# AdaLN-modulated linear attention, top-2 mixture-of-experts layer and feed-forward block

A Trainium2 kernel in raw Bass, and a series of changes to it. Each change is traced through the code, then its result is given.

The kernel runs three phases, each engine with its own program and every order between engines set by counting semaphores. The attention phase pipelines 16 sequences of 256 tokens over 21 steps. It ends by scattering token payloads, from gpsimd, into 8 expert regions of 640 slots in HBM. The expert phase takes the 8 experts in turn with two-slot buffers such as `xs`, `slot_tok` and `ys`, and adds the results into `acc_d` by accumulating indirect DMA. The last phase takes 8 groups of 512 tokens through a residual, a normalisation, a modulated feed-forward pair of matmuls and a store, again with two slots chosen by `q`.

## The inputs

The reference program's inputs, by name, type and shape:

~~~text
L0_attn_x: float32 [16, 256, 128]
L0_attn_norm1_scale: float32 [128]
L0_attn_norm2_scale: float32 [128]
L0_attn_Wq: float32 [128, 128]
L0_attn_bq: float32 [128]
L0_attn_Wk: float32 [128, 128]
L0_attn_bk: float32 [128]
L0_attn_Wv: float32 [128, 128]
L0_attn_bv: float32 [128]
L0_attn_Wg: float32 [128, 128]
L0_attn_bg: float32 [128]
L0_attn_Wo: float32 [128, 128]
L0_attn_bo: float32 [128]
L0_attn_router_W: float32 [128, 8]
L0_attn_router_b: float32 [8]
L0_attn_W1: float32 [8, 128, 512]
L0_attn_b1: float32 [8, 512]
L0_attn_W2: float32 [8, 512, 128]
L0_attn_b2: float32 [8, 128]
L0_ffn_w1: float32 [128, 512]
L0_ffn_b1: float32 [512]
L0_ffn_w2: float32 [512, 128]
L0_ffn_b2: float32 [128]
L0_c: float32 [16, 128]
L0_wmod: float32 [128, 768]
~~~

## The kernel

This version passes the check below. Parts that the changes do not touch are left out, as marked.

~~~python
from contextlib import ExitStack
import numpy as np
import concourse.bass as bass
from concourse import mybir
F32 = mybir.dt.float32
BF16 = mybir.dt.bfloat16
U32 = mybir.dt.uint32
ALU = mybir.AluOpType
ACT = mybir.ActivationFunctionType
AX = mybir.AxisListType
P = 128
BATCH, SEQ, C = 16, 256, 128
TOKENS = BATCH * SEQ
TILES = TOKENS // P
TPB = SEQ // P
HEADS = 16
DK = C // HEADS
CHUNK = 64
CHUNKS = SEQ // CHUNK
SW = C + HEADS
EXPERTS, TOPK = 8, 2
CAPACITY = int(1.25 * TOKENS / EXPERTS)
HID = 512
HB = HID // P
ST = CAPACITY // P
SLOTS = EXPERTS * CAPACITY
ID, G1, G2, E1, E2, PAY = C, C + 1, C + 2, C + 3, C + 4, C + 5
PAIR = 2 * TPB
IN_LOOP = -1
STEPS = BATCH + 5
ROUTE = 17
FAR = 1.0e5
NSUP = BATCH // 2
SUPT = 2 * TPB
SPLIT = 384
PARTS = ((0, SPLIT), (SPLIT, CAPACITY))
K_IDENT, K_TRI, K_KTAB, K_QTAB = 0, 128, 256, 768
K_MASK = 1280
K_IOTA = K_MASK + SW
K_BASE = K_IOTA + EXPERTS
K_TOK = K_BASE + EXPERTS
K_SEL = K_TOK + PAIR
K_ALL = K_SEL + 3
V_S1, V_S2, V_FB1 = 0, 1, 2
V_B1 = V_FB1 + HB
V_ALL = V_B1 + EXPERTS * HB
B_KVG = 0
B_Q = 3 * C
B_O = B_Q + 2 * C
B_R = B_O + C
B_ALL = B_R + EXPERTS
QUARTER = [slice(TILES // 4 * i, TILES // 4 * (i + 1)) for i in range(4)]
SA, CA, GA, SB, CB, GB = (slice(C * i, C * i + C) for i in range(6))
def constants():
# ... lines 55 to 60 left out
    cos = np.tile(np.concatenate([np.cos(ang), np.cos(ang)], 1), (1, HEADS))
    sin = np.tile(np.concatenate([-np.sin(ang), np.sin(ang)], 1), (1, HEADS))
# ... lines 63 to 74 left out
def adaln_moe(nc, x_d, c_d, wmod_d, wkvg_d, wq_d, wo_d, wr_d, w1_d, w2_d, f1_d, f2_d,
              vec_d, b2_d, bias_d, const_d, empty_d, out_d):
    mod_d = nc.dram_tensor("mod_rows", [BATCH, 6 * C], F32).ap()
    slot_d = nc.dram_tensor("slots", [SLOTS, PAY], F32).ap()
    acc_d = nc.dram_tensor("acc", [TOKENS + CAPACITY, C], F32).ap()
    with ExitStack() as ctx:
        def sb(name, shape, dt=F32):
            return ctx.enter_context(nc.sbuf_tensor(name, shape, dt))
        def sem(name):
            return ctx.enter_context(nc.semaphore(name))
        def sems(name, n=2):
            return [sem(f"{name}{i}") for i in range(n)]
        ps = ctx.enter_context(nc.psum_tensor("ps", [P, 8, 512], F32))
# ... lines 88 to 184 left out
        slot_id = sb("slot_id", [P, 2, ST])
        slot_tok = [sb(f"slot_tok{i}", [P, ST], U32) for i in range(2)]
        ac = sb("ac", [P, 2, SUPT, C])
        ga_rows = sb("ga_rows", [P, BATCH, C])
        gb_rows = sb("gb_rows", [P, BATCH, C])
        x2 = sb("x2", [P, 2, SUPT, C])
        stat2 = sb("stat2", [P, SUPT, 6])
        mv2 = sb("mv2", [P, SUPT, 2])
        var2 = sb("var2", [P, SUPT])
        rstd2 = sb("rstd2", [P, 2, SUPT])
        nmr2 = sb("nmr2", [P, 2, SUPT])
        spare = sb("spare", [P, 2])
        xh2 = sb("xh2", [P, SUPT, C])
        modc = sb("modc", [P, 2, 2, 2])
        hT = sb("hT", [P, 2, SUPT * P])
        hid2 = sb("hid2", [P, 2, HB, SUPT * P])
        y2 = sb("y2", [P, SUPT, C])
        res = sb("res", [P, 2, SUPT, C])
        ld_const, ld_c, ld_wmod, ld_bias, ld_vec, ld_empty = (sem(f"ld_{n}") for n in ("const", "c", "wmod", "bias", "vec", "empty"))
        ld_ident, ld_sel, bias_first, rows_mm, rows_ok = (sem(n) for n in ("ld_ident", "ld_sel", "bias_first", "rows_mm", "rows_ok"))
        ld_x = sems("ld_x", 4)
        ld_kvg, ld_q, ld_o, ld_r, ld_ffn = (sem(f"ld_{n}") for n in ("kvg", "q", "o", "r", "ffn"))
# ... lines 207 to 225 left out
        ld_w1, ld_w2, ld_slots = sems("ld_w1"), sems("ld_w2"), sems("ld_slots")
        (x_tr, xeT_ok, up_mm, gelu_ok, down_mm, yb_ok, ys_ok, gate_step, slot_gate_ok, slot_id_ok, slot_tok_ok, expert_ok, added) = (
            sem(n) for n in ("x_tr", "xeT_ok", "up_mm", "gelu_ok", "down_mm", "yb_ok", "ys_ok", "gate_step",
                             "slot_gate_ok", "slot_id_ok", "slot_tok_ok", "expert_ok", "added"))
        ld_b2, ld_gains, scatter_go = sem("ld_b2"), sem("ld_gains"), sem("scatter_go")
        ld_ac, st_out = sems("ld_ac"), sems("st_out")
        (ga_step, x2_ok, stat2_ok, mv2_ok, var2_ok, rstd2_ok, xh2_ok, modc_ok, x2_tr, hT_ok, up2_mm, gelu2_ok, down2_mm,
         y2_ok, y2_gated, res_ok, spare_ok) = (
            sem(n) for n in ("ga_step", "x2_ok", "stat2_ok", "mv2_ok", "var2_ok", "rstd2_ok", "xh2_ok", "modc_ok", "x2_tr",
                             "hT_ok", "up2_mm", "gelu2_ok", "down2_mm", "y2_ok", "y2_gated", "res_ok", "spare_ok"))
        bcol_ok, x2_kept, tri_ok, nmr2_ok = sem("bcol_ok"), sem("x2_kept"), sem("tri_ok"), sem("nmr2_ok")
        rowf_ok, slot_ok = sem("rowf_ok"), sem("slot_ok")
        scattered = sems("scattered", 4)
        block = ctx.enter_context(nc.Block())
        kk_ps = ps[:, 0, 0:TPB * C].rearrange("p (t n) -> p t n", t=TPB)
        vg_ps = ps[:, 1, :].rearrange("p (t n) -> p t n", t=TPB)
        q_ps = ps[:, 2, :]
        hnT_ps = ps[:, 3, 0:SEQ]
        tr_ps = ps[:, 3, SEQ:2 * SEQ]
        kv_ps = ps[:, 4:6, :]
        num_ps = ps[:, 6, 0:TPB * SW].rearrange("p (t n) -> p t n", t=TPB)
# ... lines 247 to 249 left out
        def wait(eng, s, n):
            if not isinstance(n, int) or n > 0:
                eng.wait_ge(s, n)
        def attention_phase(eng, step):
            for s in range(7):
                step(s, s // 2, s % 4, s)
            with eng.Fori(1, 3, 1) as turn:
                for i in range(1, 5):
                    step(turn * 4 + 2 + i, turn * 2 + 1 + i // 2, (i + 2) % 4, IN_LOOP)
            for s in range(BATCH - 1, STEPS):
                step(s, s // 2, s % 4, s)
        def by_twos(eng, step):
            for e in range(2):
                step(e, e, e)
            with eng.Fori(1, 3, 1) as turn:
                for q in range(2):
                    step(turn * 2 + q, q, IN_LOOP)
            for e in range(6, 8):
                step(e, e - 6, e)
        def live(key, lag):
            return key == IN_LOOP or 0 <= key - lag < BATCH
        @block.sync
        def _(sp):
            def load_x(i):
                n = TILES // 4
                sp.dma_start(x[:, n * i:n * i + n, :],
                             x_d[n * i * P:n * (i + 1) * P, :].rearrange("(t p) c -> p t c", p=P)).then_inc(ld_x[i], 16)
            def load_rows(b, j):
                wait(sp, h_ok, b - 1)
                sp.dma_start(rows[:, j % 2, :], mod_d[bass.ds(b, 1), 0:2 * C].to_broadcast([P, 2 * C])).then_inc(ld_rows[j % 2], 16)
# ... lines 280 to 283 left out
            sp.dma_start(konst[0:3, K_SEL:K_ALL], const_d[0:3, K_SEL:K_ALL]).then_inc(ld_sel, 16)
            sp.dma_start(bias[:, :], bias_d[0:1, :].to_broadcast([3, B_ALL])).then_inc(ld_bias, 16)
            sp.dma_start(vec[:, :], vec_d).then_inc(ld_vec, 16)
            sp.dma_start(konst[:, K_TRI:K_SEL], const_d[:, K_TRI:K_SEL]).then_inc(ld_const, 16)
# ... lines 288 to 298 left out
            def load_w1(e, q):
                wait(sp, up_mm, 8 * (e - 1))
                sp.dma_start(w1[:, q, :], w1_d[bass.ds(e, 1), :, :].rearrange("a k n -> k (a n)")).then_inc(ld_w1[q], 16)
            def load_w2(e, q):
                wait(sp, down_mm, 2 * (e - 1))
                sp.dma_start(w2[:, q, :, :], w2_d[bass.ds(e, 1), :, :].rearrange("a (b p) c -> p (a b) c", p=P)).then_inc(ld_w2[q], 16)
            def empty_slots():
                sp.wait_ge(ld_empty, 16)
                for e in range(EXPERTS):
                    sp.dma_start(slot_d[e * CAPACITY:(e + 1) * CAPACITY, :].rearrange("(t p) c -> p t c", p=P),
                                 empty[:, :, :]).then_inc(st_empty, 16)
                sp.dma_start(acc_d[TOKENS:TOKENS + CAPACITY, :].rearrange("(t p) c -> p t c", p=P),
                             empty[:, :, 0:C]).then_inc(st_dummy, 16)
            def step(s, half, j, key):
                if live(key, 0) and key not in (0, 1):
                    load_rows(s, j)
                if key == 3:
                    empty_slots()
                    for e in range(2):
                        load_w1(e, e)
                        load_w2(e, e)
                    sp.dma_start(b2_rows[:, :, :], b2_d.unsqueeze(0).to_broadcast([P, EXPERTS + 1, C])).then_inc(ld_b2, 16)
                    sp.dma_start(ga_rows[:, :, :], mod_d[:, GA].unsqueeze(0).to_broadcast([P, BATCH, C])).then_inc(ld_gains, 16)
                    sp.dma_start(gb_rows[:, :, :], mod_d[:, GB].unsqueeze(0).to_broadcast([P, BATCH, C])).then_inc(ld_gains, 16)
                    sp.dma_start(f1[:, :], f1_d).then_inc(ld_ffn, 16)
                    sp.dma_start(f2[:, :, :], f2_d.rearrange("(b p) c -> p b c", p=P)).then_inc(ld_ffn, 16)
                if live(key, 3):
                    sp.wait_ge(x1_ok, s - 2)
                    sp.dma_start(acc_d[bass.ds((s - 3) * SEQ, SEQ), :].rearrange("(t p) c -> p t c", p=P),
                                 x1[:, (j + 1) % 2, :, :]).then_inc(st_x1[(j + 1) % 2], 16)
            attention_phase(sp, step)
            for i in range(2):
                sp.wait_ge(st_x1[i], 16 * (BATCH // 2))
            for i in range(4):
                sp.wait_ge(scattered[i], 64 * (BATCH // 4))
            sp.wait_ge(st_dummy, 16)
            def expert_step(e, q, key):
                wait(sp, x_tr, 2 * (e - 1))
                wait(sp, slot_id_ok, e - 1)
                wait(sp, gate_step, 2 * (e - 1))
                sp.dma_start(xs[q][:, :, :], slot_d[bass.ds(e * CAPACITY, CAPACITY), :].rearrange("(t p) c -> p t c", p=P))\
                  .then_inc(ld_slots[q], 16)
                if key not in (0, 1):
                    load_w1(e, q)
                    load_w2(e, q)
            by_twos(sp, expert_step)
            sp.wait_ge(added, 16 * ST * EXPERTS)
            def group_step(g, q, key):
                wait(sp, ga_step, g - 1)
                sp.dma_start(ac[:, q, :, :], acc_d[bass.ds(g * (SUPT * P), SUPT * P), :].rearrange("(t p) c -> p t c", p=P))\
                  .then_inc(ld_ac[q], 16)
            by_twos(sp, group_step)
            for i in range(2):
                sp.wait_ge(st_out[i], 16 * NSUP // 2)
        @block.gpsimd
        def _(pool):
            pool.memset(power[:, :], -0.5).then_inc(setup_pool, 1)
            pool.memset(ones3[:, :], 1.0).then_inc(setup_pool, 1)
            pool.memset(ones[:, :], 1.0).then_inc(setup_pool, 1)
# ... lines 358 to 363 left out
            def norm_scale(i):
                pool.wait_ge(stat_ok, i + 1)
                pool.tensor_tensor(rstd[:, QUARTER[i]], var[:, QUARTER[i]], power[:, QUARTER[i]], ALU.pow).then_inc(rstd_ok, 1)
            norm_scale(0)
            def scatter(j, i):
                q, t, k = (j + 3) % 4 // 2, TPB * ((j + 3) % 2) + i // 2, i % 2
                pool.indirect_dma_start(
                    slot_d[:, :], bass.IndirectOffsetOnAxis(row_u[q][:, t, k:k + 1], 0),
                    pay[q][:, t, :], None,
                    bounds_check=SLOTS - 1, oob_is_err=False).then_inc(scattered[(j + 3) % 4], 16)
            def by_halves(k):
                return k.rearrange("p t (h u d) -> p (t h) u d", u=2, d=DK // 2)
            def step(s, half, j, key):
                if key == 5:
                    pool.wait_ge(st_empty, 16 * EXPERTS)
                if live(key, 0):
                    pool.wait_ge(ms1_ok, s + 1)
                    pool.tensor_tensor(r1[:, j % 2, :], ms1[:, j % 2, :], power[:, 0:TPB], ALU.pow).then_inc(r1_ok, 1)
                if live(key, 5) and j % 2 == 1:
                    pool.wait_ge(row_ok, half - 1)
                    pool.wait_ge(gates_ok, 3 * (half - 1))
                    pool.wait_ge(xf_ok, s - 3)
                    pool.tensor_tensor(tok[:, :], tok[:, :], pair_tokens[:, :], ALU.add).then_inc(tok_ok, 1)
                if live(key, 5):
                    scatter(j, 0)
                if live(key, 1):
                    pool.wait_ge(qab_ok, s)
                    wait(pool, qrel_ok, s - 1)
                    pool.tensor_tensor(qa[:, :], qab[:, 0:SEQ], qab[:, SEQ:2 * SEQ], ALU.add).then_inc(qa_ok, 1)
                if live(key, 5):
                    scatter(j, 1)
                    scatter(j, 2)
                if live(key, 2):
                    pool.wait_ge(ms2_ok, s - 1)
                    pool.tensor_tensor(r2[:, j % 2, :], ms2[:, j % 2, :], power[:, 0:TPB], ALU.pow).then_inc(r2_ok, 1)
                if live(key, 0):
                    pool.wait_ge(kab_ok, s + 1)
                    wait(pool, krel_ok, s)
                    pool.tensor_tensor(by_halves(ka[:, :, :]), by_halves(kab[:, 0, :, :]),
                                       by_halves(kab[:, 1, :, :])[:, :, ::-1, :], ALU.add).then_inc(ka_ok, 1)
                if key in (0, 1, 2):
                    norm_scale(key + 1)
                if live(key, 5):
                    scatter(j, 3)
            attention_phase(pool, step)
            def expert_step(e, q, key):
                pool.wait_ge(slot_tok_ok, e + 1)
                wait(pool, added, 16 * ST * e)
                by_parts = key in (EXPERTS - 2, EXPERTS - 1)
                pool.wait_ge(ys_ok, 2 * e + (1 if by_parts else 2))
                wait(pool, scatter_go, e)
                pool.tensor_tensor(spare[:, 1:2], power[:, 0:1], power[:, 0:1], ALU.mult).then_inc(scatter_go, 1)
                for t in range(ST):
                    if by_parts and t * P == SPLIT:
                        pool.wait_ge(ys_ok, 2 * e + 2)
                    pool.indirect_dma_start(acc_d[:, :], bass.IndirectOffsetOnAxis(slot_tok[q][:, t:t + 1], 0),
                                            ys[q][:, t, :], None, compute_op=ALU.add).then_inc(added, 16)
            by_twos(pool, expert_step)
            def group_step(g, q, key):
                pool.wait_ge(var2_ok, g + 1)
                wait(pool, xh2_ok, g - 1)
                pool.tensor_tensor(rstd2[:, q, :], var2[:, :], power[:, 0:SUPT], ALU.pow).then_inc(rstd2_ok, 1)
            by_twos(pool, group_step)
        @block.scalar
        def _(act):
            act.wait_ge(ld_c, 16)
            act.activation(cond_t[:, :], cond[:, :], ACT.Tanh, scale=0.5).then_inc(tanh_c, 1)
            act.wait_ge(ld_bias, 16)
            act.wait_ge(ld_sel, 16)
            act.activation(bpart[:, 0, :], bias[:, :], ACT.Copy).then_inc(bias_first, 1)
            act.wait_ge(bias_first, 1)
            act.activation(bsum[:, :], bpart[:, 0, :], ACT.Copy, scale=konst[0:3, K_SEL:K_SEL + 1]).then_inc(bias_first, 1)
            act.wait_ge(nmr_ok, 1)
            act.wait_ge(ld_vec, 16)
            def step(s, half, j, key):
                q = j % 2
                if live(key, 2):
                    act.wait_ge(qa_ok, s - 1)
                    wait(act, qphi_ok, s - 2)
                    act.activation(qrel[:, :], qa[:, :], ACT.Relu).then_inc(qrel_ok, 1)
                if live(key, 3):
                    act.wait_ge(x1_ok, s - 2)
# ... lines 446 to 468 left out
                if live(key, 1):
                    act.wait_ge(ka_ok, s)
                    wait(act, kphi_ok, s - 1)
                    act.activation(kexp[:, :, :], ka[:, :, :], ACT.Exp).then_inc(kexp_ok, 1)
                if live(key, 0):
                    act.wait_ge(h_ok, s + 1)
# ... lines 475 to 480 left out
                if live(key, 1):
                    act.activation(krel[:, :, :], ka[:, :, :], ACT.Relu).then_inc(krel_ok, 1)
                if live(key, 3):
                    act.wait_ge(xf_tr, s - 2)
                    wait(act, logit_mm, s - 3)
                    act.activation(xfT[:, :], tr_ps, ACT.Copy, scale=vec[:, V_S2:V_S2 + 1]).then_inc(xfT_ok, 1)
                if live(key, 1):
                    act.wait_ge(vg_mm, s)
# ... lines 489 to 500 left out
                if live(key, 1):
                    wait(act, gnum_ok, s - 2)
                    act.activation(gate[:, 1 - q, :, :], vg_ps[:, :, C:2 * C], ACT.Tanh, scale=0.5).then_inc(g_ok, 1)
                if live(key, 0):
                    act.wait_ge(hn_tr, s + 1)
                    wait(act, q_mm, s - 1)
                    act.activation(hnT[:, q, :], hnT_ps, ACT.Copy, scale=vec[:, V_S1:V_S1 + 1]).then_inc(hnT_ok, 1)
                if q == 0 and live(key, 4):
                    act.wait_ge(ldiff_ok, half - 1)
                    act.activation(lexp[:, :], ldiff[:, :], ACT.Exp).then_inc(lexp_ok, 1)
                if live(key, 1):
                    act.wait_ge(qa_ok, s)
                    wait(act, qphi_ok, s - 1)
                    act.activation(qexp[:, :], qa[:, :], ACT.Exp).then_inc(qexp_ok, 1)
            attention_phase(act, step)
            def expert_step(e, q, key):
                act.wait_ge(bcol_ok, e + 1)
                wait(act, down_mm, 2 * (e - 1))
                for k in range(HB):
                    for i, (a, b) in enumerate(PARTS):
                        act.wait_ge(up_mm, 8 * e + 2 * k + i + 1)
                        act.activation(hid[:, q, k, a:b], ps[:, 2 + 2 * (k % 2) + i, 0:b - a], ACT.Gelu,
                                       bias=bcol[:, q, k:k + 1]).then_inc(gelu_ok, 1)
            by_twos(act, expert_step)
            def normalised(g, q):
                act.wait_ge(nmr2_ok, g + 1)
                wait(act, x2_tr, g)
                for t in range(SUPT):
                    ins = act.activation(xh2[:, t, :], x2[:, q, t, :], ACT.Identity,
                                         bias=nmr2[:, q, t:t + 1], scale=rstd2[:, q, t:t + 1])
                ins.then_inc(xh2_ok, 1)
            def modulated(g, q):
                act.wait_ge(x2_tr, g + 1)
                act.wait_ge(modc_ok, g + 1)
                wait(act, up2_mm, 4 * (g - 1))
                for i in range(2):
                    act.activation(hT[:, q, SEQ * i:SEQ * i + SEQ], ps[:, 0, SEQ * i:SEQ * i + SEQ], ACT.Identity,
                                   scale=modc[:, q, i, 1:2], bias=modc[:, q, i, 0:1]).then_inc(hT_ok, 1)
            def store(g, q):
                act.wait_ge(res_ok, g + 1)
                act.dma_start(out_d[bass.ds(g * (SUPT * P), SUPT * P), :].rearrange("(t p) c -> p t c", p=P),
                              res[:, q, :, :]).then_inc(st_out[q], 16)
            def group_step(g, q, key):
                wait(act, down2_mm, g - 1)
                for k in range(HB):
                    act.wait_ge(up2_mm, 4 * g + k + 1)
                    act.activation(hid2[:, q, k, :], ps[:, 2 + k % 2, :], ACT.Gelu,
                                   bias=vec[:, V_FB1 + k:V_FB1 + k + 1]).then_inc(gelu2_ok, 1)
                    if k == 0 and key != NSUP - 1:
                        normalised(g + 1, 1 - q)
                    if k == 2 and key != NSUP - 1:
                        modulated(g + 1, 1 - q)
                if key not in (0, 1):
                    store(g - 2, q)
            normalised(0, 0)
            modulated(0, 0)
            by_twos(act, group_step)
            store(NSUP - 2, 0)
            store(NSUP - 1, 1)
        @block.vector
        def _(dve):
            def norm_stats(i):
                tiles = QUARTER[i]
                dve.wait_ge(ld_x[i], 16)
# ... lines 565 to 567 left out
                dve.tensor_tensor(mean[:, tiles], stat[:, tiles, 1], stat[:, tiles, 4], ALU.add).then_inc(ln_step, 1)
                dve.tensor_tensor(dmean[:, tiles], stat[:, tiles, 1], stat[:, tiles, 4], ALU.subtract).then_inc(ln_step, 1)
                dve.tensor_tensor(var[:, tiles], stat[:, tiles, 2], stat[:, tiles, 5], ALU.add).then_inc(ln_step, 1)
                dve.wait_ge(ln_step, 6 * i + 3)
# ... lines 572 to 577 left out
            def norm_bias(i):
                dve.wait_ge(rstd_ok, i + 1)
                dve.scalar_tensor_tensor(out=nmr[:, QUARTER[i]], in0=mean[:, QUARTER[i]], scalar=-1.0, in1=rstd[:, QUARTER[i]],
                                         op0=ALU.mult, op1=ALU.mult).then_inc(nmr_ok, 1)
# ... lines 582 to 595 left out
            dve.wait_ge(ld_sel, 16)
            dve.tensor_tensor(bias[:, :], bias[:, :], bpart[:, 0, :], ALU.subtract).then_inc(bias_step, 1)
            dve.wait_ge(bias_step, 1)
            dve.tensor_copy(bpart[:, 1, :], bias[:, :]).then_inc(bias_step, 1)
            norm_bias(0)
            dve.wait_ge(bias_step, 2)
            dve.scalar_tensor_tensor(out=bsum[:, :], in0=bpart[:, 1, :], scalar=sel[:, 1:2], in1=bsum[:, :],
                                     op0=ALU.mult, op1=ALU.add).then_inc(bias_step, 1)
            dve.tensor_tensor(bias[:, :], bias[:, :], bpart[:, 1, :], ALU.subtract).then_inc(bias_step, 1)
            def last_bias_part():
                dve.wait_ge(bias_step, 4)
                dve.scalar_tensor_tensor(out=bias3[:, :], in0=bias[:, :], scalar=sel[:, 2:3], in1=bsum[:, :],
                                         op0=ALU.mult, op1=ALU.add).then_inc(bias_ok, 1)
            def modulation():
# ... lines 610 to 618 left out
                dve.wait_ge(mod_step, 6)
                dve.tensor_scalar(mod_s[:, :, :], mod_s[:, :, :], 1.0, None, ALU.subtract).then_inc(mod_step, 1)
                dve.tensor_scalar(mod_m[:, :, :], mod_m[:, :, :], 0.25, None, ALU.max).then_inc(mod_step, 1)
                dve.wait_ge(mod_step, 8)
                dve.tensor_tensor(g, mod_s[:, :, :], mod_m[:, :, :], ALU.mult).then_inc(mod_ok, 1)
            def modulation_columns():
                dve.wait_ge(modT_mm, 1)
                dve.wait_ge(ld_vec, 16)
                dve.tensor_copy(modT[:, :, :], ps[:, 7, 32:32 + 2 * BATCH].rearrange("p (k b) -> p b k", k=2)).then_inc(modT_ok, 1)
                dve.tensor_copy(tri[:, :], konst[:, K_TRI:K_TRI + P]).then_inc(tri_ok, 1)
                dve.tensor_scalar(tok[:, :], konst[:, K_TOK:K_TOK + PAIR], 0.0, None, ALU.add).then_inc(tok_ok, 1)
            ktab = konst[:, K_KTAB:K_KTAB + 512].rearrange("p (a t n) -> p a t n", a=2, t=TPB)
# ... lines 631 to 634 left out
            def route_top(p, s):
                dve.wait_ge(logit_mm, s - 2)
                dve.tensor_copy(logit[:, :, :], logit_ps).then_inc(logit_ok, 1)
                dve.wait_ge(logit_ok, p + 1)
                dve.tensor_copy(before[:, :], count[:, :]).then_inc(before_ok, 1)
                for t in range(PAIR):
                    dve.max(top[:, t, :], logit[:, t, :]).then_inc(routing, 1)
                dve.wait_ge(routing, ROUTE * p + 4)
                dve.tensor_tensor(ldiff[:, :], top[:, :, 1], top[:, :, 0], ALU.subtract).then_inc(ldiff_ok, 1)
                for t in range(PAIR):
                    dve.max_index(topi[:, t, :], top[:, t, :], logit[:, t, :]).then_inc(routing, 1)
# ... lines 646 to 659 left out
            def route_place(p):
                dve.wait_ge(pos_mm, p + 1)
                dve.tensor_tensor(slot[:, :, :], pos_ps, base, ALU.add).then_inc(slot_ok, 1)
                dve.tensor_scalar(over[:, :, :], pos_ps, float(CAPACITY), FAR, ALU.is_ge, ALU.mult).then_inc(slot_ok, 1)
# ... lines 664 to 682 left out
            def step(s, half, j, key):
# ... lines 684 to 725 left out
                if live(key, 1):
                    dve.wait_ge(krel_ok, s)
                    wait(dve, kvA_mm, s - 2)
                    dve.scalar_tensor_tensor(out=kphi[:, 1 - q, :, :], in0=kexp[:, :, :], scalar=1.0, in1=krel[:, :, :],
                                             op0=ALU.min, op1=ALU.add).then_inc(kphi_ok, 1)
                    dve.wait_ge(q_mm, s)
                    wait(dve, qa_ok, s - 1)
                    dve.tensor_tensor(qab[:, :], q_ps, qtab, ALU.mult).then_inc(qab_ok, 1)
                if q == 0 and live(key, 4):
                    route_top(half - 2, s)
# ... lines 736 to 748 left out
                if live(key, 1):
                    dve.wait_ge(kvA_mm, s)
                    dve.tensor_tensor(state[:, 0:2, :], kv_ps[:, 0, 0:2 * SW].rearrange("p (a n) -> p a n", a=2), mask,
                                      ALU.mult).then_inc(stateA_ok, 1)
                    dve.wait_ge(qrel_ok, s)
                    wait(dve, num_mm, s - 2)
                    dve.scalar_tensor_tensor(out=qphi[:, 1 - q, :], in0=qexp[:, :], scalar=1.0, in1=qrel[:, :],
                                             op0=ALU.min, op1=ALU.add).then_inc(qphi_ok, 1)
                if live(key, 0):
                    dve.wait_ge(kk_mm, s + 1)
                    wait(dve, ka_ok, s)
                    dve.tensor_tensor(kab[:, :, :, :], kk_ps.unsqueeze(1).to_broadcast([P, 2, TPB, C]), ktab, ALU.mult).then_inc(kab_ok, 1)
                if q == 0 and live(key, 4):
                    route_place(half - 2)
# ... lines 763 to 767 left out
            def slots_in(e, q):
                dve.wait_ge(ld_slots[q], 8 * (e - q) + 16)
                wait(dve, expert_ok, e - 1)
                wait(dve, slot_gate_ok, e - 1)
                for k, (gcol, ecol) in enumerate(((G1, E1), (G2, E2))):
                    dve.scalar_tensor_tensor(out=choice_gate[:, q, k, :], in0=xs[q][:, :, ecol], scalar=expert[:, q:q + 1], in1=xs[q][:, :, gcol],
                                             op0=ALU.is_equal, op1=ALU.mult).then_inc(gate_step, 1)
                wait(dve, slot_tok_ok, e - 1)
                dve.tensor_scalar(slot_id[:, q, :], xs[q][:, :, ID], 1.0, None, ALU.mult).then_inc(slot_id_ok, 1)
                dve.wait_ge(gate_step, 2 * e + 2)
                dve.tensor_scalar(expert[:, q:q + 1], expert[:, q:q + 1], 2.0, None, ALU.add).then_inc(expert_ok, 1)
                wait(dve, gelu_ok, 8 * (e - 1))
                dve.tensor_scalar(bcol[:, q, :], vec[:, bass.ds(e * HB + V_B1, HB)], 1.0, None, ALU.mult).then_inc(bcol_ok, 1)
                for i, (a, b) in enumerate(PARTS):
                    dve.wait_ge(x_tr, 2 * e + i + 1)
                    wait(dve, up_mm, 8 * (e - 1))
                    dve.tensor_scalar(xeT[:, q, a:b], ps[:, i, 0:b - a], vec[:, V_S2:V_S2 + 1], None, ALU.mult).then_inc(xeT_ok, 1)
            def gated(e, q, i):
                a, b = PARTS[i]
                t0, t1 = a // P, b // P
                if i == 0:
                    wait(dve, added, 16 * ST * (e - 1))
                    dve.wait_ge(slot_id_ok, e + 1)
                    dve.tensor_copy(slot_tok[q][:, :], slot_id[:, q, :]).then_inc(slot_tok_ok, 1)
                    wait(dve, ys_ok, 2 * e)
                    dve.tensor_tensor(slot_gate[:, :], choice_gate[:, q, 0, :], choice_gate[:, q, 1, :], ALU.add).then_inc(slot_gate_ok, 1)
                dve.wait_ge(down_mm, 2 * e + i + 1)
                wait(dve, ys_ok, 2 * (e - 1) + i + 1)
                dve.tensor_tensor(yb[:, t0:t1, :], ps[:, 6 + i, 0:b - a].rearrange("p (t c) -> p t c", c=C),
                                  b2_rows[:, bass.ds(e, 1), :].to_broadcast([P, t1 - t0, C]), ALU.add).then_inc(yb_ok, 1)
                dve.wait_ge(yb_ok, 2 * e + i + 1)
                dve.wait_ge(slot_gate_ok, e + 1)
                dve.tensor_tensor(ys[q][:, t0:t1, :], yb[:, t0:t1, :],
                                  slot_gate[:, t0:t1].unsqueeze(2).to_broadcast([P, t1 - t0, C]),
                                  ALU.mult).then_inc(ys_ok, 1)
            def expert_step(e, q, key):
                if key != 0:
                    gated(e - 1, 1 - q, 0)
                if key != EXPERTS - 1:
                    slots_in(e + 1, 1 - q)
                if key != 0:
                    gated(e - 1, 1 - q, 1)
            slots_in(0, 0)
            dve.wait_ge(ld_b2, 16)
            by_twos(dve, expert_step)
            for i in range(2):
                gated(EXPERTS - 1, 1, i)
            dve.wait_ge(ld_gains, 32)
            def group_in(g, q):
                dve.wait_ge(ld_ac[q], 8 * (g - q) + 16)
                wait(dve, xh2_ok, g - 1)
                dve.tensor_tensor(x2[:, q, :, :].rearrange("p (b t) c -> p b t c", b=2),
                                  ac[:, q, :, :].rearrange("p (b t) c -> p b t c", b=2),
                                  ga_rows[:, bass.ds(g * 2, 2), :].unsqueeze(2).to_broadcast([P, 2, TPB, C]), ALU.mult).then_inc(ga_step, 1)
                dve.wait_ge(ga_step, g + 1)
                dve.tensor_tensor(x2[:, q, :, :], x2[:, q, :, :], x[:, bass.ds(g * SUPT, SUPT), :], ALU.add).then_inc(x2_ok, 1)
                dve.wait_ge(x2_ok, g + 1)
                for t in range(SUPT):
                    dve.bn_stats(stat2[:, t, :], x2[:, q, t, :]).then_inc(stat2_ok, 1)
                dve.wait_ge(stat2_ok, SUPT * (g + 1))
                dve.memset(spare[:, 0:1], 0.0).then_inc(spare_ok, 1)
                for t in range(SUPT):
                    dve.bn_aggr(mv2[:, t, :], stat2[:, t, :]).then_inc(mv2_ok, 1)
                dve.wait_ge(mv2_ok, SUPT * (g + 1))
                wait(dve, rstd2_ok, g)
                dve.tensor_scalar(var2[:, :], mv2[:, :, 1], 1e-5, None, ALU.add).then_inc(var2_ok, 1)
                dve.tensor_scalar(x[:, bass.ds(g * SUPT, SUPT), :], x2[:, q, :, :], 1.0, None, ALU.mult).then_inc(x2_kept, 1)
                wait(dve, hT_ok, 2 * (g - 1))
                dve.tensor_scalar(modc[:, q, :, :], modT[:, bass.ds(g * 2, 2), :], 1.0, None, ALU.mult).then_inc(modc_ok, 1)
                dve.wait_ge(rstd2_ok, g + 1)
                dve.scalar_tensor_tensor(out=nmr2[:, q, :], in0=mv2[:, :, 0], scalar=-1.0, in1=rstd2[:, q, :],
                                         op0=ALU.mult, op1=ALU.mult).then_inc(nmr2_ok, 1)
            def result(g, q):
                dve.wait_ge(down2_mm, g + 1)
                wait(dve, res_ok, g)
                dve.tensor_tensor(y2[:, :, :], ps[:, 4 + q, :].rearrange("p (t c) -> p t c", c=C),
                                  b2_rows[:, EXPERTS:EXPERTS + 1, :].to_broadcast([P, SUPT, C]), ALU.add).then_inc(y2_ok, 1)
                dve.wait_ge(y2_ok, g + 1)
                rows_of = y2[:, :, :].rearrange("p (b t) c -> p b t c", b=2)
                dve.tensor_tensor(rows_of, rows_of, gb_rows[:, bass.ds(g * 2, 2), :].unsqueeze(2).to_broadcast([P, 2, TPB, C]),
                                  ALU.mult).then_inc(y2_gated, 1)
                dve.wait_ge(y2_gated, g + 1)
                wait(dve, st_out[q], 8 * (g - q))
                dve.wait_ge(x2_kept, g + 1)
                dve.tensor_tensor(res[:, q, :, :], y2[:, :, :], x[:, bass.ds(g * SUPT, SUPT), :], ALU.add).then_inc(res_ok, 1)
            def group_step(g, q, key):
                if key not in (NSUP - 2, NSUP - 1):
                    group_in(g + 2, q)
                if key != 0:
                    result(g - 1, 1 - q)
            group_in(0, 0)
            group_in(1, 1)
            by_twos(dve, group_step)
            result(NSUP - 1, 1)
        @block.tensor
        def _(pe):
            pe.wait_ge(ld_ident, 16)
            pe.wait_ge(silu_ok, 1)
            pe.transpose(ps[:, 7, 0:BATCH], silu[:, :], ident[0:BATCH, 0:BATCH]).then_inc(siluT_mm, 1)
            pe.wait_ge(siluT_ok, 1)
            pe.wait_ge(ld_wmod, 16)
# ... lines 869 to 874 left out
            def modulation_columns():
                pe.wait_ge(mod_ok, 1)
                for i, part in enumerate((SB, CB)):
                    ins = pe.transpose(ps[:, 7, 32 + BATCH * i:32 + BATCH * (i + 1)], mod[:, part], ident[0:BATCH, 0:BATCH])
                ins.then_inc(modT_mm, 1)
            def project(out, q, t, cols):
                pe.matmul(out[:, t, :], hnT[:, q, P * t:P * t + P], wkvg[:, cols], start=True, stop=False)
                return pe.matmul(out[:, t, :], ones3[:, 0:P], bias3[:, cols], start=False, stop=True)
            def kv_state(q, c):
                out = kv_ps[:, c // 2, (c % 2) * SW:(c % 2) * SW + SW]
                ends = [P] * ((c + 1) // 2) + [CHUNK] * ((c + 1) % 2)
                for t, end in enumerate(ends):
                    ins = pe.matmul(out, kphi[0:end, q, t, :], vone[0:end, q, t, :], start=(t == 0), stop=(t == len(ends) - 1))
                return ins
            def step(s, half, j, key):
# ... lines 890 to 896 left out
                if key == 4:
                    pe.wait_ge(tri_ok, 1)
                if live(key, 1):
                    wait(pe, qab_ok, s - 1)
                    for i in range(2):
                        cols = slice(SEQ * i, SEQ * i + SEQ)
# ... lines 903 to 948 left out
                if live(key, 0):
# ... lines 950 to 953 left out
                    pe.wait_ge(hnT_ok, s + 1)
                    wait(pe, kab_ok, s)
                    for t in range(TPB):
                        ins = project(kk_ps, q, t, slice(0, C))
# ... lines 958 to 996 left out
            def transpose_slots(e, q):
                pe.wait_ge(ld_slots[q], 8 * (e - q) + 16)
                wait(pe, xeT_ok, 2 * e)
                for t in range(ST):
                    i, at = (0, P * t) if P * t < SPLIT else (1, P * t - SPLIT)
                    ins = pe.transpose(ps[:, i, at:at + P], xs[q][:, t, 0:C], ident)
                    if t in (SPLIT // P - 1, ST - 1):
                        ins.then_inc(x_tr, 1)
            def up(e, q, k):
                if k == 0:
                    pe.wait_ge(ld_w1[q], 8 * (e - q) + 16)
                wait(pe, gelu_ok, 8 * e + 2 * k - 2)
                for i, (a, b) in enumerate(PARTS):
                    if k == 0:
                        pe.wait_ge(xeT_ok, 2 * e + i + 1)
                    pe.matmul(ps[:, 2 + 2 * (k % 2) + i, 0:b - a], w1[:, q, P * k:P * k + P], xeT[:, q, a:b],
                              start=True, stop=True).then_inc(up_mm, 1)
            def down(e, q, t):
                i, at = (0, P * t) if P * t < SPLIT else (1, P * t - SPLIT)
                if t == 0:
                    pe.wait_ge(ld_w2[q], 8 * (e - q) + 16)
                    pe.wait_ge(gelu_ok, 8 * e + 8)
                if at == 0:
                    wait(pe, yb_ok, 2 * (e - 1) + i + 1)
                for k in range(HB):
                    ins = pe.matmul(ps[:, 6 + i, at:at + P], hid[:, q, k, P * t:P * t + P], w2[:, q, k, :],
                                    start=(k == 0), stop=(k == HB - 1))
                if t in (SPLIT // P - 1, ST - 1):
                    ins.then_inc(down_mm, 1)
            def expert_step(e, q, key):
                for k in range(HB):
                    up(e, q, k)
                    if key != 0:
                        down(e - 1, 1 - q, k)
                if key != EXPERTS - 1:
                    transpose_slots(e + 1, 1 - q)
                if key != 0:
                    down(e - 1, 1 - q, ST - 1)
# ... lines 1035 to 1038 left out
            def transpose_group(g):
                pe.wait_ge(xh2_ok, g + 1)
                wait(pe, hT_ok, 2 * g)
                for t in range(SUPT):
                    ins = pe.transpose(ps[:, 0, P * t:P * t + P], xh2[:, t, :], ident)
                ins.then_inc(x2_tr, 1)
            def up2(g, q, k):
                if k == 0:
                    pe.wait_ge(hT_ok, 2 * g + 2)
                wait(pe, gelu2_ok, 4 * g + k - 1)
                pe.matmul(ps[:, 2 + k % 2, :], f1[:, P * k:P * k + P], hT[:, q, :], start=True, stop=True).then_inc(up2_mm, 1)
            def down2(g, q, t):
                if t == 0:
                    pe.wait_ge(gelu2_ok, 4 * g + 4)
                    wait(pe, y2_ok, g - 1)
                for k in range(HB):
                    ins = pe.matmul(ps[:, 4 + q, P * t:P * t + P], hid2[:, q, k, P * t:P * t + P], f2[:, k, :],
                                    start=(k == 0), stop=(k == HB - 1))
                if t == SUPT - 1:
                    ins.then_inc(down2_mm, 1)
            def group_step(g, q, key):
                for k, tiles in enumerate(((0,), (1, 2), (3,), ())):
                    up2(g, q, k)
                    if k == 2 and key != NSUP - 1:
                        transpose_group(g + 1)
                    if key != 0:
                        for t in tiles:
                            down2(g - 1, 1 - q, t)
            pe.wait_ge(ld_ffn, 32)
            transpose_group(0)
            by_twos(pe, group_step)
            for t in range(SUPT):
                down2(NSUP - 1, 1, t)
def kernel(L0_attn_x, L0_attn_norm1_scale, L0_attn_norm2_scale, L0_attn_Wq, L0_attn_bq, L0_attn_Wk, L0_attn_bk,
           L0_attn_Wv, L0_attn_bv, L0_attn_Wg, L0_attn_bg, L0_attn_Wo, L0_attn_bo, L0_attn_router_W, L0_attn_router_b,
# ... lines 1074 to 1076 left out
    def flat(a):
        return np.ascontiguousarray(np.asarray(a))
# ... lines 1079 to 1103 left out
    args = [nc.dram_tensor(f"in_{n}", a.shape, F32, kind="ExternalInput").ap() for n, a in arrays.items()]
    out = nc.dram_tensor("out", (TOKENS, C), F32, kind="ExternalOutput").ap()
# ... lines 1106 to 1109 left out
~~~

## The check

Each version is built for the chip and then run in the instruction-level simulator with its race detector on. The run must end, and the outputs must be finite and agree with the reference within bounds. A version can fail by a data race (a PSUM bank conflict among them), a semaphore race, a deadlock, NaN or inf, wrong values, a read of memory that it has not written, or a refusal by the build. The simulator fills memory that was never written with NaN and refuses most reads of bytes that still belong to an earlier tile.

## Change 1, to the kernel above

~~~diff
--- before.py
+++ after.py
@@ -374,25 +374,33 @@
             def by_halves(k):
                 return k.rearrange("p t (h u d) -> p (t h) u d", u=2, d=DK // 2)
             def step(s, half, j, key):
-                if key == 5:
-                    pool.wait_ge(st_empty, 16 * EXPERTS)
+                if live(key, 1):
+                    pool.wait_ge(kab_ok, s)
+                    wait(pool, krel_ok, s - 1)
+                    pool.tensor_tensor(by_halves(ka[:, :, :]), by_halves(kab[:, 0, :, :]),
+                                       by_halves(kab[:, 1, :, :])[:, :, ::-1, :], ALU.add).then_inc(ka_ok, 1)
+                if live(key, 6):
+                    scatter((j + 2) % 4, 1)
                 if live(key, 0):
                     pool.wait_ge(ms1_ok, s + 1)
                     pool.tensor_tensor(r1[:, j % 2, :], ms1[:, j % 2, :], power[:, 0:TPB], ALU.pow).then_inc(r1_ok, 1)
+                if live(key, 6):
+                    scatter((j + 2) % 4, 2)
+                if live(key, 1):
+                    pool.wait_ge(qab_ok, s)
+                    wait(pool, qrel_ok, s - 1)
+                    pool.tensor_tensor(qa[:, :], qab[:, 0:SEQ], qab[:, SEQ:2 * SEQ], ALU.add).then_inc(qa_ok, 1)
+                if live(key, 6):
+                    scatter((j + 2) % 4, 3)
+                if key == 5:
+                    pool.wait_ge(st_empty, 16 * EXPERTS)
                 if live(key, 5) and j % 2 == 1:
                     pool.wait_ge(row_ok, half - 1)
                     pool.wait_ge(gates_ok, 3 * (half - 1))
                     pool.wait_ge(xf_ok, s - 3)
                     pool.tensor_tensor(tok[:, :], tok[:, :], pair_tokens[:, :], ALU.add).then_inc(tok_ok, 1)
                 if live(key, 5):
-                    scatter(j, 0)
-                if live(key, 1):
-                    pool.wait_ge(qab_ok, s)
-                    wait(pool, qrel_ok, s - 1)
-                    pool.tensor_tensor(qa[:, :], qab[:, 0:SEQ], qab[:, SEQ:2 * SEQ], ALU.add).then_inc(qa_ok, 1)
-                if live(key, 5):
-                    scatter(j, 1)
-                    scatter(j, 2)
+                    scatter((j + 3) % 4, 0)
                 if live(key, 2):
                     pool.wait_ge(ms2_ok, s - 1)
                     pool.tensor_tensor(r2[:, j % 2, :], ms2[:, j % 2, :], power[:, 0:TPB], ALU.pow).then_inc(r2_ok, 1)
~~~

The change reorders the gpsimd attention `step`, adding a lag-1 `ka` add at its head, moving `scatter` parts 1 and 2 to lag 6, adding a part 3 there beside the one kept at lag 5, and shifting the arguments of the `scatter` calls it touches. Two things are to be checked: whether every block's four parts are scattered exactly once with that block's `row_u`, `pay` and `scattered` indices, and whether `ka` is computed, and `ka_ok` raised, once per block.

`scatter` maps its own argument: it derives the `row_u`, `pay` and `scattered` indices from `(j + 3) % 4`, and with `j = s % 4` at lag 5 that is block `s - 5` modulo 4. The new calls pass `(j + 3) % 4` and `(j + 2) % 4`, and `scatter` adds 3 again. At step 5 `j` is 1, so block 0's part 0 takes `row_u[1]` and `scattered[3]` instead of `row_u[0]` and `scattered[0]`, with `row_ok` awaited only at 1. That is a fault, but it starts at step 5.

For `ka`, the new lag-1 add opens `step`, while the lag-0 add further down is kept. At step 0 the lag-0 add writes `ka` and raises `ka_ok` to 1. Scalar's step 1 passes `act.wait_ge(ka_ok, s)` and reads `ka` in the `ACT.Exp`.

Gpsimd's step 1 begins with the lag-1 add. `kab_ok` at 1 is already met, and `wait(pool, krel_ok, s - 1)` has count 0, so no wait is issued. `ka` is written a second time with nothing ordering it after scalar's read, a data race four steps before the misdirected scatters.

Verdict: it fails with a data race.

Result: the version failed with a data race.

~~~text
RaceCondition: Single-core race (core 0)
WRITE(ka) without proper synchronization with prior op READ(ka) which is Activation instruction #13, but this WRITE is only synchronized with Activation instructions through #10.
Prior Instruction I-912 : ACT Activation wait:S[ka_ok]>=1 out=[dt.float32@kexp_set:[[256, 128], [1, 256]]] in=[dt.float32@ka_set:[[256, 128], [1, 256]], 0, 1, 0] func=ActivationFunctionType.Exp  update:S[kexp_ok]++1
Current Instruction I-335 :  PL TensorTensor wait:S[kab_ok]>=1 out=[dt.float32@ka_set:[[256, 128], [1, 256]]] in=[dt.float32@kab_set:[[512, 128], [1, 256]], dt.float32@kab_set+260:[[512, 128], [8, 32], [-4, 2], [1, 4]]] op=AluOpType.add  update:S[ka_ok]++1
~~~

## Change 2, to the kernel above

~~~diff
--- before.py
+++ after.py
@@ -191,8 +191,7 @@
         stat2 = sb("stat2", [P, SUPT, 6])
         mv2 = sb("mv2", [P, SUPT, 2])
         var2 = sb("var2", [P, SUPT])
-        rstd2 = sb("rstd2", [P, 2, SUPT])
-        nmr2 = sb("nmr2", [P, 2, SUPT])
+        rstd2 = sb("rstd2", [P, SUPT])
         spare = sb("spare", [P, 2])
         xh2 = sb("xh2", [P, SUPT, C])
         modc = sb("modc", [P, 2, 2, 2])
@@ -233,7 +232,7 @@
          y2_ok, y2_gated, res_ok, spare_ok) = (
             sem(n) for n in ("ga_step", "x2_ok", "stat2_ok", "mv2_ok", "var2_ok", "rstd2_ok", "xh2_ok", "modc_ok", "x2_tr",
                              "hT_ok", "up2_mm", "gelu2_ok", "down2_mm", "y2_ok", "y2_gated", "res_ok", "spare_ok"))
-        bcol_ok, x2_kept, tri_ok, nmr2_ok = sem("bcol_ok"), sem("x2_kept"), sem("tri_ok"), sem("nmr2_ok")
+        bcol_ok, x2_kept, tri_ok = sem("bcol_ok"), sem("x2_kept"), sem("tri_ok")
         rowf_ok, slot_ok = sem("rowf_ok"), sem("slot_ok")
         scattered = sems("scattered", 4)
         block = ctx.enter_context(nc.Block())
@@ -409,20 +408,22 @@
             def expert_step(e, q, key):
                 pool.wait_ge(slot_tok_ok, e + 1)
                 wait(pool, added, 16 * ST * e)
-                by_parts = key in (EXPERTS - 2, EXPERTS - 1)
-                pool.wait_ge(ys_ok, 2 * e + (1 if by_parts else 2))
+                if key == EXPERTS - 1:
+                    pool.wait_ge(ys_ok, 2 * e + 1)
+                else:
+                    pool.wait_ge(ys_ok, 2 * e + 2)
                 wait(pool, scatter_go, e)
                 pool.tensor_tensor(spare[:, 1:2], power[:, 0:1], power[:, 0:1], ALU.mult).then_inc(scatter_go, 1)
                 for t in range(ST):
-                    if by_parts and t * P == SPLIT:
+                    if key == EXPERTS - 1 and t * P == SPLIT:
                         pool.wait_ge(ys_ok, 2 * e + 2)
                     pool.indirect_dma_start(acc_d[:, :], bass.IndirectOffsetOnAxis(slot_tok[q][:, t:t + 1], 0),
                                             ys[q][:, t, :], None, compute_op=ALU.add).then_inc(added, 16)
             by_twos(pool, expert_step)
             def group_step(g, q, key):
                 pool.wait_ge(var2_ok, g + 1)
-                wait(pool, xh2_ok, g - 1)
-                pool.tensor_tensor(rstd2[:, q, :], var2[:, :], power[:, 0:SUPT], ALU.pow).then_inc(rstd2_ok, 1)
+                wait(pool, xh2_ok, g)
+                pool.tensor_tensor(rstd2[:, :], var2[:, :], power[:, 0:SUPT], ALU.pow).then_inc(rstd2_ok, 1)
             by_twos(pool, group_step)
         @block.scalar
         def _(act):
@@ -522,13 +523,6 @@
                         act.activation(hid[:, q, k, a:b], ps[:, 2 + 2 * (k % 2) + i, 0:b - a], ACT.Gelu,
                                        bias=bcol[:, q, k:k + 1]).then_inc(gelu_ok, 1)
             by_twos(act, expert_step)
-            def normalised(g, q):
-                act.wait_ge(nmr2_ok, g + 1)
-                wait(act, x2_tr, g)
-                for t in range(SUPT):
-                    ins = act.activation(xh2[:, t, :], x2[:, q, t, :], ACT.Identity,
-                                         bias=nmr2[:, q, t:t + 1], scale=rstd2[:, q, t:t + 1])
-                ins.then_inc(xh2_ok, 1)
             def modulated(g, q):
                 act.wait_ge(x2_tr, g + 1)
                 act.wait_ge(modc_ok, g + 1)
@@ -546,13 +540,10 @@
                     act.wait_ge(up2_mm, 4 * g + k + 1)
                     act.activation(hid2[:, q, k, :], ps[:, 2 + k % 2, :], ACT.Gelu,
                                    bias=vec[:, V_FB1 + k:V_FB1 + k + 1]).then_inc(gelu2_ok, 1)
-                    if k == 0 and key != NSUP - 1:
-                        normalised(g + 1, 1 - q)
                     if k == 2 and key != NSUP - 1:
                         modulated(g + 1, 1 - q)
                 if key not in (0, 1):
                     store(g - 2, q)
-            normalised(0, 0)
             modulated(0, 0)
             by_twos(act, group_step)
             store(NSUP - 2, 0)
@@ -815,7 +806,6 @@
             dve.wait_ge(ld_gains, 32)
             def group_in(g, q):
                 dve.wait_ge(ld_ac[q], 8 * (g - q) + 16)
-                wait(dve, xh2_ok, g - 1)
                 dve.tensor_tensor(x2[:, q, :, :].rearrange("p (b t) c -> p b t c", b=2),
                                   ac[:, q, :, :].rearrange("p (b t) c -> p b t c", b=2),
                                   ga_rows[:, bass.ds(g * 2, 2), :].unsqueeze(2).to_broadcast([P, 2, TPB, C]), ALU.mult).then_inc(ga_step, 1)
@@ -835,8 +825,11 @@
                 wait(dve, hT_ok, 2 * (g - 1))
                 dve.tensor_scalar(modc[:, q, :, :], modT[:, bass.ds(g * 2, 2), :], 1.0, None, ALU.mult).then_inc(modc_ok, 1)
                 dve.wait_ge(rstd2_ok, g + 1)
-                dve.scalar_tensor_tensor(out=nmr2[:, q, :], in0=mv2[:, :, 0], scalar=-1.0, in1=rstd2[:, q, :],
-                                         op0=ALU.mult, op1=ALU.mult).then_inc(nmr2_ok, 1)
+                wait(dve, x2_tr, g)
+                for t in range(SUPT):
+                    ins = dve.tensor_scalar(xh2[:, t, :], x2[:, q, t, :], mv2[:, t, 0:1], rstd2[:, t:t + 1],
+                                            ALU.subtract, ALU.mult)
+                ins.then_inc(xh2_ok, 1)
             def result(g, q):
                 dve.wait_ge(down2_mm, g + 1)
                 wait(dve, res_ok, g)
@@ -851,12 +844,11 @@
                 dve.wait_ge(x2_kept, g + 1)
                 dve.tensor_tensor(res[:, q, :, :], y2[:, :, :], x[:, bass.ds(g * SUPT, SUPT), :], ALU.add).then_inc(res_ok, 1)
             def group_step(g, q, key):
-                if key not in (NSUP - 2, NSUP - 1):
-                    group_in(g + 2, q)
+                if key != NSUP - 1:
+                    group_in(g + 1, 1 - q)
                 if key != 0:
                     result(g - 1, 1 - q)
             group_in(0, 0)
-            group_in(1, 1)
             by_twos(dve, group_step)
             result(NSUP - 1, 1)
         @block.tensor
@@ -1058,9 +1050,9 @@
                     ins.then_inc(down2_mm, 1)
             def group_step(g, q, key):
                 for k, tiles in enumerate(((0,), (1, 2), (3,), ())):
+                    if k == 3 and key != NSUP - 1:
+                        transpose_group(g + 1)
                     up2(g, q, k)
-                    if k == 2 and key != NSUP - 1:
-                        transpose_group(g + 1)
                     if key != 0:
                         for t in tiles:
                             down2(g - 1, 1 - q, t)
~~~

The change moves the second normalisation from scalar to vector, drops `nmr2`, single-buffers `rstd2`, runs `group_in` one group ahead, moves `transpose_group` and splits only the last expert's scatter. Two things are to be checked: whether `x2_tr`, `xh2_ok` and `rstd2_ok` waits form no cycle across the engines' orders, and whether `rstd2`, `xh2` and `x2` are rewritten only after their last readers.

In step `g` vector calls `group_in(g + 1, 1 - q)` before `result(g - 1, 1 - q)`, so `xh2_ok` at `g + 2` needs no `down2_mm` from that step. Its `rstd2_ok` at `g + 2` needs `var2_ok` from earlier in the same call and `xh2_ok` at `g + 1` from the previous call. Its `x2_tr` at `g + 1` needs `transpose_group(g)`, one tensor step back. Tensor's `transpose_group(g + 1)` follows `up2` at `k == 2`, which needs `gelu2_ok` at `4 * g + 1`; scalar raises that at `k == 0`, before `modulated(g + 1, 1 - q)` waits. The `hT_ok` counts that the two calls await, `2 * g` and `2 * g + 2`, come from `modulated` calls before scalar's step `g`. No circle closes.

`rstd2` is rewritten after `wait(pool, xh2_ok, g)`, raised by the last of four `tensor_scalar` reads on vector's strict FIFO queue. `xh2` is rewritten after `wait(dve, x2_tr, g)`; the Trainium skill's TensorE page has matmuls, hence transposes, complete in program order.

`x2[:, q]` in group `g` last held group `g - 2`. In between, `group_in` for `g - 1` waits for `rstd2_ok` at `g`, which gpsimd raises only after `xh2_ok` at `g - 1`, the last read of group `g - 2`. Expert 6's scatter now waits for `ys_ok` at 14, which vector reaches without an `added` count of expert 6.

Verdict: it passes the check.

Result: the version passed the check.

## Change 3, on top of change 2

~~~diff
--- before.py
+++ after.py
@@ -844,8 +844,8 @@
                 dve.wait_ge(x2_kept, g + 1)
                 dve.tensor_tensor(res[:, q, :, :], y2[:, :, :], x[:, bass.ds(g * SUPT, SUPT), :], ALU.add).then_inc(res_ok, 1)
             def group_step(g, q, key):
-                if key != NSUP - 1:
-                    group_in(g + 1, 1 - q)
+                if key not in (NSUP - 2, NSUP - 1):
+                    group_in(g + 2, q)
                 if key != 0:
                     result(g - 1, 1 - q)
             group_in(0, 0)
~~~

The change makes the vector `group_step` call `group_in(g + 2, q)` for all but the last two groups, leaving the single `group_in(0, 0)` call before the loop. Two things are to be checked: whether every group from 0 to `NSUP - 1` passes through `group_in` once, and whether the counts awaited inside `group_in`, such as `ga_step` and `x2_tr`, are reachable at each call.

`by_twos` runs `g` from 0 to 7. `group_in(g + 2, q)` is called for `g` 0 to 5, giving groups 2 to 7, and the call before the loop gives group 0. Group 1 never passes through.

Each call raises `ga_step` once, so `group_in(2, 0)`, the second call, brings it to 2 and then asks for 3 in `dve.wait_ge(ga_step, g + 1)`. Vector would stop there, but the multiply ahead of that wait is met first.

That multiply writes `x2[:, 0]`, the half that group 0 used. At the end of `group_in(0, 0)` the copy that raises `x2_kept` and the four `tensor_scalar` into `xh2` read this half. The write waits only for `ld_ac[0]` at 32, and sync's load for group 2 waits for `ga_step` at 1, raised by group 0's first multiply. The last wait taken in `group_in(0, 0)` is `rstd2_ok` at 1, which through `var2_ok` covers vector up to the `var2` add, before the copy. No wait orders the write after those reads, which is a data race.

Verdict: it fails with a data race.

Result: the version failed with a data race.

~~~text
RaceCondition: Single-core race (core 0)
WRITE(x2) without proper synchronization with prior op READ(x2) which is DVE instruction #635, but this WRITE is only synchronized with DVE instructions through #634.
Prior Instruction I-3049 : DVE TensorScalarPtr out=[dt.float32@x_set:[[4096, 128], [1, 512]]] in=[dt.float32@x2_set:[[1024, 128], [1, 512]], 1] op0=AluOpType.mult reverse0=False op1=AluOpType.bypass reverse1=False apply_transpose=False is_tensor_scalar_addr=False is_scalar_tensor_tensor=False is_tensor_tensor_scan=False negate_second_output=False  update:S[x2_kept]++1
Current Instruction I-3057 : DVE TensorTensor wait:S[ld_ac0]>=32 out=[dt.float32@x2_set:[[1024, 128], [1, 512]]] in=[dt.float32@ac_set:[[1024, 128], [1, 512]], dt.float32@ga_rows_set+512:[[2048, 128], [128, 2], [0, 2], [1, 128]]] op=AluOpType.mult  update:S[ga_step]++1
~~~

## Change 4, on top of change 2

~~~diff
--- before.py
+++ after.py
@@ -334,7 +334,7 @@
             def expert_step(e, q, key):
                 wait(sp, x_tr, 2 * (e - 1))
                 wait(sp, slot_id_ok, e - 1)
-                wait(sp, gate_step, 2 * (e - 1))
+                wait(sp, slot_gate_ok, e - 1)
                 sp.dma_start(xs[q][:, :, :], slot_d[bass.ds(e * CAPACITY, CAPACITY), :].rearrange("(t p) c -> p t c", p=P))\
                   .then_inc(ld_slots[q], 16)
                 if key not in (0, 1):
~~~

The change replaces the sync engine's wait on `gate_step` before reloading `xs[q]` with a wait on `slot_gate_ok` at `e - 1`. Two things are to be checked: whether `slot_gate_ok` at that count implies that both `choice_gate` reads of the old `xs[q]` have finished, and whether vector reaches that `slot_gate` add without needing the load that is being held.

Before loading expert `e`, sync must see expert `e - 2` done with `xs[q]`. The two `choice_gate` instructions for `e - 2` are in `slots_in`, each raising `gate_step`. Further down that call, `dve.wait_ge(gate_step, 2 * e + 2)` with `e - 2` put in asks for `2 * (e - 1)`, so vector goes no further until both have completed. The `slot_gate` add for `e - 2` is issued later, in `gated(e - 2, q, 0)`, and raises `slot_gate_ok` to `e - 1`. That count thus implies the old `gate_step` count. The `x_tr` and `slot_id_ok` waits still cover the other printed reads of `xs[q]`.

Vector's step `e - 1` runs `gated` part 0 for expert `e - 2` and only then `slots_in` for expert `e`, the call that waits for the held load. Ahead of the `slot_gate` add stand `added` at `16 * ST * (e - 3)`, `slot_id_ok` at `e - 1` and `ys_ok` at `2 * (e - 2)`. These belong to experts up to `e - 4`, `e - 2` and `e - 3`. For `e` 0 and 1 the count is not positive and `wait` issues nothing, so the load is always released.

Verdict: it passes the check.

Result: the version passed the check.

## Change 5, to the kernel above

~~~diff
--- before.py
+++ after.py
@@ -409,12 +409,14 @@
             def expert_step(e, q, key):
                 pool.wait_ge(slot_tok_ok, e + 1)
                 wait(pool, added, 16 * ST * e)
-                by_parts = key in (EXPERTS - 2, EXPERTS - 1)
-                pool.wait_ge(ys_ok, 2 * e + (1 if by_parts else 2))
+                if key == EXPERTS - 1:
+                    pool.wait_ge(ys_ok, 2 * e + 1)
+                else:
+                    pool.wait_ge(ys_ok, 2 * e + 2)
                 wait(pool, scatter_go, e)
                 pool.tensor_tensor(spare[:, 1:2], power[:, 0:1], power[:, 0:1], ALU.mult).then_inc(scatter_go, 1)
                 for t in range(ST):
-                    if by_parts and t * P == SPLIT:
+                    if key == EXPERTS - 1 and t * P == SPLIT:
                         pool.wait_ge(ys_ok, 2 * e + 2)
                     pool.indirect_dma_start(acc_d[:, :], bass.IndirectOffsetOnAxis(slot_tok[q][:, t:t + 1], 0),
                                             ys[q][:, t, :], None, compute_op=ALU.add).then_inc(added, 16)
~~~

The change makes gpsimd wait for both `ys_ok` parts before scattering the second-to-last expert, keeping the split wait for the last expert alone. Two things are to be checked: whether vector can raise `ys_ok` to `2 * e + 2` without needing `added` counts from that same expert, and whether each `ys` tile is complete before its scatter is issued on both paths.

Gpsimd now asks for `ys_ok` at 14 before any scatter of expert 6. Vector produces both increments in its step 7, as `gated(6, 0, 0)` and `gated(6, 0, 1)`, with no `slots_in` between since `key` is `EXPERTS - 1`. The first part waits for `added` at `16 * ST * (e - 1)`, which is 400 and stands for experts 0 to 4. The second part waits for `down_mm`, `ys_ok` at 12, `yb_ok` and `slot_gate_ok`, and has no `added` wait. Expert 7's first part, queued after both, waits for 480, experts 0 to 5. Gpsimd can therefore hold expert 6 until 14 without holding vector.

`gated` raises `ys_ok` after writing `ys[q]` tiles 0 to 2 and again after tiles 3 and 4. On the path for experts 0 to 6 the count `2 * e + 2` stands ahead of the loop over `t`, so all five tiles are written before the first scatter. For expert 7, count 15 covers tiles 0 to 2, and at `t` 3, where `t * P` is 384, gpsimd waits for 16 before the last two tiles.

Verdict: it passes the check.

Result: the version passed the check.

## Change 6, on top of change 2

~~~diff
--- before.py
+++ after.py
@@ -849,6 +849,7 @@
                 if key != 0:
                     result(g - 1, 1 - q)
             group_in(0, 0)
+            group_in(1, 1)
             by_twos(dve, group_step)
             result(NSUP - 1, 1)
         @block.tensor
@@ -1050,9 +1051,9 @@
                     ins.then_inc(down2_mm, 1)
             def group_step(g, q, key):
                 for k, tiles in enumerate(((0,), (1, 2), (3,), ())):
-                    if k == 3 and key != NSUP - 1:
+                    up2(g, q, k)
+                    if k == 2 and key != NSUP - 1:
                         transpose_group(g + 1)
-                    up2(g, q, k)
                     if key != 0:
                         for t in tiles:
                             down2(g - 1, 1 - q, t)
~~~

The change adds a `group_in(1, 1)` call before the vector loop and moves `transpose_group(g + 1)` to follow `up2` at `k == 2`. Two things are to be checked: whether each group passes through `group_in` exactly once, so that `x` and the semaphore counts match the group, and whether `transpose_group` at its new place waits on no work queued behind it.

Ahead of its loop vector now runs `group_in(0, 0)` and `group_in(1, 1)`. `group_step` still calls `group_in(g + 1, 1 - q)`, so at `g` 0 it runs `group_in(1, 1)` a second time. By then `ga_step` is 2. Sync's `group_step` for group 3 waits for `ga_step` at `g - 1`, which is 2, and then loads group 3 over `ac[:, 1]`, taking `ld_ac[1]` from 16 to 32. The repeated call waits for `8 * (1 - 1) + 16`, only 16, and its multiply reads `ac[:, 1]`. Nothing orders that read against the load, so this is a data race. The same call would also add into `x2` an `x` that already holds the kept sum, but its multiply on `ac` comes first.

At the other place, `transpose_group(g + 1)` waits for `xh2_ok` at `g + 2`. Vector's `group_step` calls `group_in` ahead of `result(g - 1, 1 - q)`, the call that needs the `down2` tile queued behind the transposes. That order holds; the repeated read of `ac` decides.

Verdict: it fails with a data race.

Result: the version failed with a data race.

~~~text
RaceCondition: Single-core race (core 0)
READ(ac) without proper synchronization with prior op WRITE(ac) that updates ld_ac1 to 32, but this READ only waited on ld_ac1 >= 16. The prior op is SDMA packets on HWDGE queue of SP (qSPDynamicHW) engines 0,1,2,3,4,5,6,7,8,9,10,11,12,13,14,15 (#88 on engine 0).
Prior Instruction I-306 :  SP DMACopy out=[dt.float32@ac_set+512:[[1024, 128], [128, 4], [1, 128]], R64[SP_bcreg0_lo:SP_bcreg0_hi]] in=[dt.float32@acc_set:R[SP_tmp_304][[128, 128], [16384, 4], [1, 128]], R64[SP_bcreg0_lo:SP_bcreg0_hi]] queue=qSPDynamicHW mode=Copy oob_is_err=True cce_op=AluOpType.bypass single_packet=False ant_dge_precooked=True  update:S[ld_ac1]+=16
[cut]
~~~
